# A change to a kernel

A Trainium2 kernel in raw Bass. Each change is traced through the code before it is run; then its result is given, and at the end why.

## The inputs

The reference program's inputs, by name, type and shape:

~~~text
x: float32 [12500, 64]
src: int32 [212500]
dst: int32 [212500]
edge_attr_64: float32 [212500, 64]
edge_type_8: int32 [212500]
L0_gnn_W1: float32 [64, 128]
L0_gnn_b1: float32 [128]
L0_gnn_gamma: float32 [128]
L0_gnn_bn_beta: float32 [128]
L0_gnn_W2: float32 [128, 64]
L0_gnn_b2: float32 [64]
L0_gnn_scale: float32 [1]
L1_gnn_W: float32 [64, 128]
L1_gnn_b: float32 [64]
L2_gnn_W: float32 [64, 64]
L2_gnn_c: float32 [1]
L3_gnn_conv_weights: float32 [8, 4, 64, 16]
L3_gnn_attn_l: float32 [8, 4, 16]
L3_gnn_attn_r: float32 [8, 4, 16]
L3_gnn_h_bias: float32 [64]
~~~

## The kernel

This version passes the check below. Parts that the changes do not touch are left out, as marked.

~~~python
from contextlib import ExitStack
import concourse.bass as bass
from concourse import mybir
F32 = mybir.dt.float32
BF16 = mybir.dt.bfloat16
I32 = mybir.dt.int32
ALU = mybir.AluOpType
ACT = mybir.ActivationFunctionType
AX = mybir.AxisListType.X
N, E, D, H = 12500, 212500, 64, 128
RELS, HEADS, DH = 8, 4, 16
P = 128
NP, NB = 125, 100
# ... lines 14 to 49 left out
HALF = STEPS * W
REL_HEADS = RELS * HEADS
IDX_PIECES = 4
# ... lines 53 to 56 left out
EPS2 = 1e-15
def build(nc, x, src, dst, edge_attr, edge_type, w0a, b0a, gamma, beta, w0b, b0b, scale0,
          w1, b1, w2, c2, w3, al3, ar3, b3, out):
    with ExitStack() as whole:
# ... lines 61 to 84 left out
        def sb(name, shape, dt, ctx=whole):
            return ctx.enter_context(nc.sbuf_tensor(name, shape, dt))
        def counter(names, ctx):
            return [nc.alloc_semaphore(name=n) for n in names.split()]
# ... lines 89 to 97 left out
        X = sb("X", [NP, NB, D], F32)
        Hn = sb("Hn", [NP, NB, D], F32)
        T = sb("T", [NP, NB, D], F32)
        eps5 = sb("eps5", [NP, 1], F32)
        last_edge = sb("last_edge", [P, NB], I32)
        has_edge = sb("has_edge", [NP, NB], F32)
        inv_deg = sb("inv_deg", [NP, NB], F32)
# ... lines 105 to 115 left out
        def bcs(a, at, width=D):
            return a[:, :, None].broadcast_to([NP, at.stop - at.start, width])
# ... lines 118 to 129 left out
        def load_indices(sp, rows, sems, pieces=range(IDX_PIECES)):
# ... lines 131 to 139 left out
            def step(ins):
                count[0] += 1
                ins.then_inc(sem, 1)
                eng.wait_ge(sem, count[0])
            return step
        def layernorm_std(act, small, eps5, var_ready, std_ready, k=1, at=slice(0, NB)):
            act.wait_ge(var_ready, k)
            nc.scalar.activation(small[:, 1, at], small[:, 1, at], ACT.Sqrt, bias=eps5, scale=1.0 / D).then_inc(std_ready, 1)
        def layernorm_relu(dve, step, small, xin, hout, var_ready, std_ready, k=1, at=slice(0, NB)):
            v = nc.vector
            m, r, xa, ha, ta = small[:, 0, at], small[:, 1, at], xin[:, at, :], hout[:, at, :], T[:, at, :]
            step(v.reduce_sum(m, xa, AX))
            step(v.scalar_tensor_tensor(ha, bcs(m, at), -1.0 / D, xa, ALU.mult, ALU.add))
            step(v.tensor_tensor(ta, ha, ha, ALU.mult))
            step(v.reduce_sum(r, ta, AX))
            dve.sem_inc(var_ready, 1)
            dve.wait_ge(std_ready, k)
            step(v.reciprocal(r, r))
            step(v.scalar_tensor_tensor(ha, ha, 0.0, bcs(r, at), ALU.max, ALU.mult))
# ... lines 159 to 173 left out
        with nc.cleanup_on_exit(), ExitStack() as ctx:
# ... lines 175 to 195 left out
            QB = NB // 4
            LN_ACT = 10
            stats = sb("stats", [NP, 2, QB, 6], F32, ctx)
# ... lines 199 to 393 left out
        def slot_free(eng, sem, c, each=1, ago=2):
# ... lines 395 to 403 left out
        def softmax_edges(layer):
# ... lines 405 to 408 left out
            with nc.cleanup_on_exit(), ExitStack() as ctx:
                def psum(name, shape):
                    return ctx.enter_context(nc.psum_tensor(f"{name}_{layer}", shape, F32))
                def buf(name, shape, dt=F32):
                    return sb(f"{name}_{layer}", shape, dt, ctx)
                def sem(name):
                    return nc.alloc_semaphore(name=f"{name}_{layer}")
# ... lines 416 to 478 left out
                with nc.Block() as block:
# ... lines 480 to 749 left out
                    def _(act):
                        a = nc.scalar
                        def widen(c, b, r):
                            act.wait_ge(got_rows[b], r * ROWS + ROWS)
                            slot_free(act, turned, c)
                            for h, at in ((0, 0), (1, HEADS + 2 * D)):
                                ins = a.activation(
# ... lines 757 to 759 left out
                        def move(c, b, r):
                            act.wait_ge(turned, c + 1)
                            if rel:
                                slot_free(act, bent, c, ago=1)
                                a.activation(score_c[:, :], ps_score[:, c % SCORES, :], ACT.Copy).then_inc(moved, 1)
                            else:
                                a.activation(ps_score[:, c % SCORES, :], ps_score[:, c % SCORES, :], ACT.Relu).then_inc(moved, 1)
# ... lines 767 to 771 left out
                        def copy_out(c, b, r):
                            act.wait_ge(back, c + 1)
                            slot_free(act, put[b], r, each=32, ago=1)
                            for j in range(2):
                                ins = a.activation(out_e[:, b, :, :, j * D:(j + 1) * D],
                                                   ps_out[:, j, :].rearrange("p (k h f) -> p h k f", k=TILES, h=HALVES), ACT.Copy)
                            ins.then_inc(copied, 1)
# ... lines 779 to 785 left out
                        else:
                            def low_hots(c, b, r):
                                slot_free(act, counted, c)
                                for g in range(PARTS):
                                    at = g * PC + c
                                    ins = a.activation(hot_low[:, b % 2, g, :], numbers[:, :], ACT.Square, bias=minus_low[:, at:at + 1])
                                ins.then_inc(parted_low, 1)
                                act.wait_ge(parted_low, c + 1)
                                a.activation(hot_low[:, b % 2, :, :], hot_low[:, b % 2, :, :], ACT.Relu, scale=-1.0, bias=1.0).then_inc(lowed, 1)
                            def node_ends(s):
                                if s == STEPS + 3:
                                    act.wait_ge(flipped, 1)
                                    a.activation(upto_t[:, :], ps_upto, ACT.Copy).then_inc(upto_ready, 1)
# ... lines 799 to 802 left out
        def mean_edges():
            with nc.cleanup_on_exit(), ExitStack() as ctx:
                def buf(name, shape, dt=F32):
                    return sb(f"m_{name}", shape, dt, ctx)
                def psum(name, shape):
                    return ctx.enter_context(nc.psum_tensor(f"m_{name}", shape, F32))
                def sem(name):
                    return nc.alloc_semaphore(name=f"m_{name}")
                MOST = -(-PC // PERIOD)
                same_b = buf("same_b", [P, SLOTS, W], BF16)
                rows = buf("rows", [P, SLOTS, TILES, HALVES * D])
                sums = buf("sums", [P, 2, W])
                out_e = buf("out_e", [P, SLOTS, HALVES, TILES, D])
# ... lines 816 to 821 stand in the diff
                low_i = buf("low_i", [P, PC], I32)
                high_i = buf("high_i", [P, 2, PC], I32)
                minus_low = buf("minus_low", [P, PARTS, PC])
                high_f = buf("high_f", [P, PARTS, PC])
# ... lines 826 to 831 left out
                ps_base = psum("ps_base", [P, W])
                ps_columns = psum("ps_columns", [P, W])
                ps_sort = psum("ps_sort", [P, W])
                got_mask, got_rows, put = ([sem(f"{n}{b}") for b in range(SLOTS)] for n in
# ... lines 836 to 843 stand in the diff
                    return (w * PC) // PERIOD
                def of_turn(w):
                    return range(cum(w), cum(w + 1))
                def unrolled(sort, *stages):
# ... lines 848 to 853 left out
                def buffer_free(eng, g, w):
                    before = g * PC + cum(w - 1) if w else (g - 1) * PC + cum(PERIOD - 1)
                    if before > 0:
                        eng.wait_ge(placed, before)
                with nc.Block() as block:
                    @block.sync
                    def _(sp):
                        def load(c, b, r):
                            slot_free(sp, summed, c, ago=SLOTS)
                            sp.sem_inc(issue, 1)
                            for h in range(HALVES):
                                sp.dma_start(same_b[h * D:(h + 1) * D, b, :],
                                             row(same, c + h * STEPS).broadcast_to([D, W])).then_inc(got_mask[b], 16)
                        def store(c, b, r):
                            sp.wait_ge(copied, c + 1)
# ... lines 869 to 874 stand in the diff
                        last_b = sp.value_load(cross_i[0:1, 0:1], min_val=HALF, max_val=EP - 1)
                        sp.dma_start(state_b[:, 0:1], scan1[bass.ds(last_b, 1), :].rearrange("a f -> f a"),
                                     allow_slow_non_contiguous=True).then_inc(got_b, 16)
                        sp.wait_ge(merged, 1)
# ... lines 879 to 895 left out
                    def _(pe):
# ... lines 897 to 908 left out
                        def sort(p, w):
# ... lines 910 to 912 left out
                            pe.wait_ge(marked, g * PERIOD + w + 1)
                            pe.wait_ge(lowered, g * PERIOD + w + 1)
                            if w == 0 and g > 0:
                                pe.wait_ge(emptied, g)
                            for j, n in enumerate(of_turn(w)):
                                nc.tensor.matmul(ps_sort[:, 0:SORTED], hot_low[:, w % 2, j, :], hot_high[:, w % 2, j, :],
                                                 start=n == 0, stop=n == PC - 1).then_inc(placed, 1)
                        unrolled(sort, (0, to_columns), (1, to_rows))
                    @block.scalar
                    def _(act):
# ... lines 923 to 932 left out
                        def keep(g):
                            act.wait_ge(placed, g * PC + PC)
                            a.activation(in_runs[:, g, :], ps_sort[:, 0:SORTED], ACT.Copy).then_inc(emptied, 1)
                        def sort(p, w):
# ... lines 937 to 943 left out
                            for j, n in enumerate(of_turn(w)):
                                ins = a.activation(hot_low[:, w % 2, j, :], numbers[:, :], ACT.Square, bias=minus_low[:, g, n:n + 1])
                            ins.then_inc(squared, 1)
                            act.wait_ge(squared, g * PERIOD + w + 1)
                            for j, n in enumerate(of_turn(w)):
                                at = g * PC + n
                                ins = a.activation(hot_low[:, w % 2, j, :], hot_low[:, w % 2, j, :], ACT.Relu,
                                                   bias=record[:, at:at + 1], scale=slope[:, at:at + 1])
# ... lines 952 to 956 left out
                    def _(dve):
# ... lines 958 to 963 left out
                        v.tensor_copy(ps_columns[:, 0:SORTED], columns[:, :]).then_inc(spread, 1)
                        dve.wait_ge(seeded, 3)
                        dve.wait_ge(spread, 1)
# ... lines 967 to 974 left out
                        def divide(g):
                            count = [0]
                            def step(ins):
                                count[0] += 1
                                ins.then_inc(split, 1)
                                dve.wait_ge(split, g * 5 + count[0])
                            dve.wait_ge(ranked, g * PC + PC)
# ... lines 982 to 987 left out
                        def sort(p, w):
                            g = p - 1
                            if w == 0:
                                if g >= 0:
                                    divide(g)
                                if p < PARTS:
                                    v.tensor_copy(ps_base[:, 0:BLOCKS], base[:, p, :]).then_inc(based, 1)
                                    dve.wait_ge(based, p + 1)
                            if g >= 0:
                                buffer_free(dve, g, w)
                                n0, n1 = cum(w), cum(w + 1)
                                v.tensor_tensor(hot_high[:, w % 2, 0:n1 - n0, :], ps_columns[:, None, 0:SORTED].broadcast_to([P, n1 - n0, SORTED]),
                                                high_f[:, g, n0:n1][:, :, None].broadcast_to([P, n1 - n0, SORTED]),
                                                ALU.is_equal).then_inc(marked, 1)
                            if p < PARTS:
                                for n in of_turn(w):
                                    at = p * PC + n
                                    if at >= 4:
                                        dve.wait_ge(ranked, at - 3)
                                    v.scalar_tensor_tensor(junk[:, at % 4, 0:BLOCKS + n], cat[:, p, 0:BLOCKS + n], cat[:, p, BLOCKS + n:BLOCKS + n + 1],
# ... lines 1008 to 1013 stand in the diff
        def hyperbolic_edges(c_col, inv_sqrt_c):
            with nc.cleanup_on_exit(), ExitStack() as ctx:
                def buf(name, shape, dt=F32):
                    return sb(f"h_{name}", shape, dt, ctx)
                def psum(name, shape):
                    return ctx.enter_context(nc.psum_tensor(f"h_{name}", shape, F32))
                def sem(name):
                    return nc.alloc_semaphore(name=f"h_{name}")
# ... lines 1022 to 1044 left out
                got_near, got_rows, put = ([sem(f"{n}{b}") for b in range(SLOTS)] for n in ("got_near", "got_rows", "put"))
                upright, got_map, placed, spread, cleared, split, compared, turned, moved, expanded, apart, squared, spaced, rooted, bounded, \
                    weighed, messaged, multiplied, ran, u_step, c_turn, d_step, r_step, l_step, issue, issue_a, pe_turn = (sem(n) for n in (
                        "upright got_map placed spread cleared split compared turned moved expanded apart squared spaced rooted bounded "
                        "weighed messaged multiplied ran u_step c_turn d_step r_step l_step issue issue_a pe_turn").split())
                HB = BT // 2
                def halves_of(ps, width):
                    return ps[:, :, 0:HB * width].rearrange("p t (k f) -> p t k f", f=width)
                def by_halves(a):
                    return a.rearrange("p (t k) f -> p t k f", t=2)
                with nc.Block() as block:
                    @block.sync
                    def _(sp):
                        sp.dma_start(block_s[:, :], block_g.rearrange("(a n) -> a n", a=1)).then_inc(got_map, 16)
                        sp.dma_start(goes_on[:, :], goes_g.rearrange("(a n) -> a n", a=1).broadcast_to([P, NT])).then_inc(got_map, 16)
# ... lines 1060 to 1117 left out
                    def _(act):
# ... lines 1119 to 1122 left out
                        def square(c, b, r):
                            act.wait_ge(apart, c + 1)
                            a.activation(diff[:, :, :], diff[:, :, :], ACT.Square).then_inc(squared, 1)
                        def root(c, b, r):
# ... lines 1127 to 1147 left out
                    def _(dve):
# ... lines 1149 to 1155 left out
                            def step(ins):
                                count[0] += 1
                                assert count[0] <= length
                                ins.then_inc(sem, 1)
                                dve.wait_ge(sem, c * length + count[0])
                            return step
                        for t in range(2):
# ... lines 1163 to 1167 left out
                            for h in range(2):
                                m = min(W, n - h * W)
                                ins = v.tensor_copy(rec_i[:, h * W:h * W + m], ps_hot[:, h, 0:m])
# ... lines 1171 to 1177 left out
                        def compare(c, b, r):
                            slot_free(dve, multiplied, c, ago=SLOTS)
                            dve.sem_inc(c_turn, 1)
                            for t in range(2):
                                ins = v.tensor_tensor(hot[:, b, t * HB:(t + 1) * HB, :], ps_place[:, :].rearrange("p (k n) -> p k n", n=P),
# ... lines 1183 to 1235 left out
        GROUP = 4
        GROUPS = NB // GROUP
        DEEP = 4
        QUARTERS = 4
        FIFTHS = 5
        FIFTH = NB // FIFTHS
        def fifth(q):
            return slice(q * FIFTH, (q + 1) * FIFTH)
# ... lines 1244 to 1249 left out
        class Linear:
            def __init__(self, ctx, name, K, M, banks_of=None, tall=None):
# ... lines 1252 to 1258 left out
                else:
                    self.ps_t = ctx.enter_context(nc.psum_tensor(f"{name}_ps_t", [K, 2, 512], F32))
                    self.ps_y = ctx.enter_context(nc.psum_tensor(f"{name}_ps_y", [NP, 2, 2 if self.wide else 1, 512], F32))
# ... lines 1262 to 1302 left out
        def spread_row(a, parts):
            return a.rearrange("(a n) -> a n", a=1).broadcast_to([parts, a.shape[0]])
        def finish_softmax():
            with nc.cleanup_on_exit(), ExitStack() as ctx:
# ... lines 1307 to 1323 left out
                got_w, ran, sq_ready, rooted, u_ready, turned, moved, hidden, biased, mean_ready, var_done, \
                    std_in, std_out, scaled, relued, z_ready, z_taken, var_ready, std_ready, normed, put, a_step = counter(
# ... lines 1326 to 1364 left out
                with nc.Block() as block:
# ... lines 1366 to 1544 left out
                    def _(act):
# ... lines 1546 to 1548 left out
                        for g in range(GROUPS + 1):
# ... lines 1550 to 1556 left out
                            if g >= 1:
                                h = g - 1
                                act.wait_ge(hidden, h + 1)
                                a.activation(Y[:, h * COLS:(h + 1) * COLS], ps_y[:, h % 2, 0:COLS], ACT.Identity,
                                             bias=cols[:, 0:1], accum_out=y_sums[:, h:h + 1]).then_inc(biased, 1)
# ... lines 1562 to 1566 left out
                        a.activation(cols[:, 7:8], cols[:, 7:8], ACT.Identity, bias=eps_h[:, :], scale=1.0 / N).then_inc(var_done, 1)
                        act.wait_ge(var_done, 3)
                        a.activation(cols[:, 4:5], cols[:, 4:5], ACT.Sqrt, bias=cols[:, 7:8], scale=1.0 / N).then_inc(std_out, 1)
                        act.wait_ge(scaled, 1)
                        for q in range(FIFTHS + 2):
                            for z0, z1, _ in (each for each in zgroups if each[2] == q):
                                a.activation(Y[:, z0 * NP:z1 * NP], Y[:, z0 * NP:z1 * NP], ACT.Relu, bias=cols[:, 6:7],
                                             scale=cols[:, 5:6]).then_inc(relued, 1)
                            if q >= 2:
                                layernorm_std(act, small, eps5[:, :], var_ready, std_ready, q - 1, piece(q - 2))
        def atanh_over(dve, step, sem_in, sem_out, k, y, norm, s, out_f, at=slice(0, NB)):
# ... lines 1578 to 1588 left out
            step(v.tensor_tensor(l1, l1, l2, ALU.subtract))
            step(v.tensor_scalar(l1, l1, 0.5, None, ALU.mult))
            step(v.tensor_scalar(q, q, 0.03, None, ALU.is_lt))
            step(v.tensor_tensor(out_f, out_f, l1, ALU.subtract))
            step(v.tensor_tensor(out_f, out_f, q, ALU.mult))
            step(v.tensor_tensor(out_f, out_f, l1, ALU.add))
            step(v.reciprocal(l2, norm))
            step(v.tensor_tensor(out_f, out_f, l2, ALU.mult))
        def logarithms(act, sem_in, sem_out, k, s, at=slice(0, NB)):
            act.wait_ge(sem_in, k)
            nc.scalar.activation(s[:, 1, at], s[:, 0, at], ACT.Ln, bias=1.0)
            nc.scalar.activation(s[:, 2, at], s[:, 0, at], ACT.Ln, bias=1.0, scale=-1.0).then_inc(sem_out, 1)
        def norms(dve, step, src_rows, out_n, sem_in, sem_out, k, at=slice(0, NB)):
            step(nc.vector.tensor_tensor(T[:, at, :], src_rows, src_rows, ALU.mult))
            step(nc.vector.reduce_sum(out_n, T[:, at, :], AX))
            dve.sem_inc(sem_in, 1)
            dve.wait_ge(sem_out, k)
        def clip_norm(step, norm, limit, factor_out, tmp):
            v = nc.vector
            step(v.tensor_scalar(tmp, norm, limit, None, ALU.max))
            step(v.reciprocal(factor_out, tmp))
            step(v.tensor_scalar(factor_out, factor_out, limit, None, ALU.mult))
            step(v.tensor_tensor(norm, norm, factor_out, ALU.mult))
        def finish_mean():
            with nc.cleanup_on_exit(), ExitStack() as ctx:
                TURNS = 3
                RING = TURNS * FIFTH
                G = sb("G1", [NP, RING, 2 * D], F32, ctx)
# ... lines 1617 to 1636 stand in the diff
                    @block.sync
# ... lines 1638 to 1644 stand in the diff
                        load_indices(sp, src3, [got_idx])
                        for h, at in enumerate(halves):
                            sp.wait_ge(tabled, h + 1)
                            for some in (slice(0, EVEN), slice(EVEN, NP)):
                                sp.dma_start(nodes(table2[0:N, :])[some, at, :], table[some, at, :]).then_inc(put, 16)
                        sp.wait_ge(scattered, 16 * PARTS * NK)
                        whole_q, rest_q = NT // P, NT % P
                        sp.dma_start(recs[:, 0:whole_q, :], perm[0:whole_q * P * P // RUN, :].rearrange(
                            "(q t r) a -> t q (r a)", t=P, r=P // RUN)).then_inc(got_rec, 16)
                        sp.dma_start(recs[0:rest_q, whole_q, :], perm[whole_q * P * P // RUN:TRASH, :].rearrange(
                            "(t r) a -> t (r a)", r=P // RUN)).then_inc(got_rec, 16)
                        sp.wait_ge(put, 64)
                        sp.wait_ge(got_rec, 32)
                        sp.wait_ge(got_final, 16)
                        sp.wait_ge(got_idx, 16 * HALVES * IDX_PIECES)
                    @block.gpsimd
                    def _(pool):
                        gather_last(pool, table_p[:, :, 0:D], scan1, gathered, EQUAL)
                        scatter_runs(pool, scattered)
                        for q in range(FIFTHS):
                            pool.wait_ge(gathered[q], 16 * FIFTH)
# ... lines 1666 to 1687 stand in the diff
                            a.activation(tile, tile, ACT.Sqrt).then_inc(root, 1)
                        def tanhs(k, to, of):
                            act.wait_ge(ask_tanh, k)
                            a.activation(to, of, ACT.Tanh).then_inc(tanhed, 1)
                        def keep(lo, hi):
                            for g in range(lo, hi):
                                act.wait_ge(lin2.multiplied, g + 1)
                                a.activation(table[:, g * GROUP:(g + 1) * GROUP, 0:D],
                                             lin2.ps_y[:, g % 2, 0, 0:GROUP * D].rearrange("p (b f) -> p b f", f=D),
                                             ACT.Copy).then_inc(lin2.taken, 1)
                        def project(lo, hi, first):
                            for g in range(lo, hi):
# ... lines 1700 to 1729 stand in the diff
                    def _(dve):
                        v = nc.vector
# ... lines 1732 to 1748 stand in the diff
                            lin1.take(dve, lambda g, y: v.tensor_tensor(
# ... lines 1750 to 1803 stand in the diff
                acc = sb("acc_s", [NP, NB, ACC2], F32, ctx)
                w_p = sb("w3_all", [P, RELS, ROW3], F32, ctx)
                w_all = w_p[0:D, :, :]
                al = sb("al", [D, RELS * HEADS * DH], F32, ctx)
                ar = sb("ar", [D, RELS * HEADS * DH], F32, ctx)
# ... lines 1809 to 1812 left out
                lin3 = Linear(ctx, "lin3", D, RELS * ROW3, tall=P)
                got_acc = counter("n2_got_acc0 n2_got_acc1 n2_got_acc2 n2_got_acc3", ctx)
                got_w, ran, var_ready, std_ready, ask_root, root, ask_tanh, tanhed, ask_exp, exped, h_ready, blank = counter(
                    "n2_got_w n2_ran n2_var_ready n2_std_ready n2_ask_root n2_root n2_ask_tanh n2_tanhed "
                    "n2_ask_exp n2_exped n2_h n2_blank", ctx)
                put = counter("n2_put0 n2_put1 n2_put2 n2_put3", ctx)
                put_v, copied = counter("n2_putv n2_copied", ctx)
                PIECE_ROWS = P // BLOCK_PIECES
                sums_b = sb("sums_b", [BLOCKS, BLOCK_PIECES, PIECE_ROWS * ACC2], F32, ctx)
                got_sums = counter("n2_got_sums0 n2_got_sums1 n2_got_sums2 n2_got_sums3", ctx)
                numbered, kept = counter("n2_numbered n2_kept", ctx)
                EACH = NB // QUARTERS
                den, fac, tmp, zn, th, nf = (s[:, j, :] for j in range(4, 10))
                with nc.Block() as block:
                    @block.sync
                    def _(sp):
                        for r in range(RELS):
                            sp.dma_start(w_all[:, r, HEADS:HEADS + D].rearrange("p (h d) -> p h d", h=HEADS),
                                         w3[r].rearrange("h i d -> i h d")).then_inc(got_w, 16)
                        for t, a in ((al, al3), (ar, ar3)):
                            sp.dma_start(t[:, :], spread_row(a.rearrange("r h d -> (r h d)"), D)).then_inc(got_w, 16)
                        by_block = acc_g.rearrange("(b j n) f -> b j (n f)", b=BLOCKS, j=BLOCK_PIECES)
                        for j in range(BLOCK_PIECES):
                            sp.wait_ge(got_sums[j], 16)
                            for some in (slice(0, BLOCKS - BLOCKS % 16), slice(BLOCKS - BLOCKS % 16, BLOCKS)):
                                sp.dma_start(by_block[some, j, :], sums_b[some, j, :]).then_inc(kept, 16)
                        sp.wait_ge(kept, 32 * BLOCK_PIECES)
# ... lines 1840 to 1910 left out
                    def _(dve):
                        v = nc.vector
                        step = stepper(dve, ran)
                        c_, sc_, isc_, clip_c_ = (c_cols[0:NP, j:j + 1] for j in range(4))
# ... lines 1915 to 1921 left out
                        for q in range(QUARTERS):
# ... lines 1923 to 1925 left out
                            f1, f2, t1, n1 = fac[:, at], nf[:, at], tmp[:, at], zn[:, at]
# ... lines 1927 to 1947 left out
        def finish_relational():
            with nc.cleanup_on_exit(), ExitStack() as ctx:
                G_p = sb("G3", [P, NB, 2 * D], F32, ctx)
                G = G_p[0:NP, :, :]
                b_row = sb("b3_row", [NP, D], F32, ctx)
                gathered = counter("n3_gathered0 n3_gathered1 n3_gathered2 n3_gathered3 n3_gathered4", ctx)
                got_w, ran, done, put = counter("n3_got_w n3_ran n3_done n3_put", ctx)
# ... lines 1955 to 2012 left out
~~~

## The check

Each version is built for the chip and then run in the instruction-level simulator with its race detector on. The run must end, and the outputs must be finite and agree with the reference within bounds. A version can fail by a data race, a semaphore race, a deadlock, NaN or inf, wrong values, a read of memory that it has not written, or a refusal by the build. The simulator fills memory that was never written with NaN and refuses most reads of bytes that still belong to an earlier tile.

## Change 1, to the kernel above

~~~diff
--- before.py
+++ after.py
@@ -816,6 +816,7 @@
                 zeros = buf("zeros", [P, ZERO_ROWS * REL_HEADS])
                 state_b = buf("state_b", [D, 1])
                 joined = buf("joined", [D, 1])
+                b_row = buf("b1_row", [NP, D])
                 junk = buf("junk", [P, 4, BLOCKS + PC])
                 slot_f = buf("slot_f", [P, PARTS, PC])
                 slot_i = buf("slot_i", [P, PC], I32)
@@ -836,8 +837,8 @@
                                                     ("got_mask", "got_rows", "put"))
                 seeded, turned, summed, back, copied, issue, blank, cleared, got_b, merged, put_cross = (sem(n) for n in (
                     "seeded turned summed back copied issue blank cleared got_b merged put_cross").split())
-                named, spread, based, ranked, split, marked, squared, lowered, placed, emptied = (sem(n) for n in (
-                    "named spread based ranked split marked squared lowered placed emptied").split())
+                named, spread, based, ranked, split, marked, squared, lowered, placed, emptied, got_bias, biased = (sem(n) for n in (
+                    "named spread based ranked split marked squared lowered placed emptied got_bias biased").split())
                 END = (STEPS - 1) % 2
                 ROWS = 16 * HALVES * TILES
                 def cum(w):
@@ -869,6 +870,7 @@
                             sp.sem_inc(issue, 1)
                             for h in range(HALVES):
                                 sp.dma_start(edge_rows(scan1, c + h * STEPS), out_e[:, b, h, :, :]).then_inc(put[b], 16)
+                        sp.dma_start(b_row[:, :], spread_row(b1, NP)).then_inc(got_bias, 16)
                         steps(sp, STEPS, (0, load), (3, store))
                         for b in range(SLOTS):
                             sp.wait_ge(put[b], 32 * (STEPS // SLOTS))
@@ -1008,6 +1010,9 @@
                                                            ps_base[:, 0:BLOCKS + n], ALU.is_equal, ALU.mult,
                                                            accum_out=slot_f[:, p, n:n + 1]).then_inc(ranked, 1)
                         unrolled(sort, (0, segment_sums))
+                        dve.wait_ge(got_bias, 16)
+                        v.tensor_tensor(X[:, :, :], X[:, :, :], b_row[:, None, :].broadcast_to([NP, NB, D]), ALU.add).then_inc(biased, 1)
+                        dve.wait_ge(biased, 1)
                         dve.wait_ge(summed, STEPS)
                         dve.wait_ge(got_b, 16)
                         v.tensor_tensor(joined[:, :], sums[0:D, END, W - 1:W], state_b[:, :], ALU.add).then_inc(merged, 1)
@@ -1617,20 +1622,26 @@
                 w_rows = sb("w1_rows", [D, 2 * D], F32, ctx)
                 w_t = sb("w1_t", [2 * D, D], F32, ctx)
                 w_p = sb("w2_s", [D, D], F32, ctx)
-                b_row = sb("b1_row", [NP, D], F32, ctx)
+                eps2_c = sb("eps2_c", [NP, 1], F32, ctx)
+                stats = sb("n1_stats", [NP, FIFTH, 6], F32, ctx)
                 s = sb("s1", [NP, 12, NB], F32, ctx)
                 table_p = sb("table2_s", [P, NB, ROW2], F32, ctx)
                 table = table_p[0:NP, :, :]
                 lin1 = Linear(ctx, "lin1", 2 * D, D)
-                lin2 = Linear(ctx, "lin2", D, D)
+                lin2 = Linear(ctx, "lin2", D, D, banks_of=lin1)
                 ps_w = lin1.ps_t[:, 0, 0:D]
                 gathered = counter("n1_gathered0 n1_gathered1 n1_gathered2 n1_gathered3 n1_gathered4", ctx)
                 got_w, ran, agg_ready, w_turned, w_moved, var_ready, std_ready, ask_root, root, ask_tanh, \
                     tanhed, ask_log, logged, p_ready, put, tabled, c_ready, c_root, scattered = counter(
                         "n1_got_w n1_ran n1_agg n1_wturned n1_wmoved n1_var_ready n1_std_ready n1_ask_root "
                         "n1_root n1_ask_tanh n1_tanhed n1_ask_log n1_logged n1_p n1_put n1_tabled n1_cready n1_croot n1_scattered", ctx)
-                got_final, got_idx, got_rec = counter("n1_got_final n1_got_idx n1_got_rec", ctx)
+                got_final, got_idx, got_rec, kept, normed, scaled, squared, spread, bent, doubled = counter(
+                    "n1_got_final n1_got_idx n1_got_rec n1_kept n1_normed n1_scaled n1_squared n1_spread n1_bent n1_doubled", ctx)
                 nf, s1, tmp, th, np_, s2, k1, tn = (s[:, j, :] for j in range(4, 12))
+                factors = ctx.enter_context(nc.psum_tensor("n1_factors", [NP, 4, P], F32))
+                by_deg, by_k = factors[:, 0, 0:NB], factors[:, 1, 0:NB]
+                less_mean, by_std, by_f, by_p = (factors[:, 2, j * FIFTH:(j + 1) * FIFTH] for j in range(4))
+                by_tanh, by_log = factors[:, 3, 0:NB // 2], factors[:, 3, NB // 2:NB]
                 EACH = GROUPS // FIFTHS
                 halves = [slice(h * NB // 2, (h + 1) * NB // 2) for h in range(2)]
                 with nc.Block() as block:
@@ -1638,7 +1649,6 @@
                     def _(sp):
                         sp.dma_start(w_rows[:, :], w1).then_inc(got_w, 16)
                         sp.dma_start(w_p[:, :], w2).then_inc(got_w, 16)
-                        sp.dma_start(b_row[:, :], spread_row(b1, NP)).then_inc(got_w, 16)
                         sp.dma_start(c_cols[:, 0:1], spread_row(c2, P)).then_inc(got_w, 16)
                         sp.dma_start(final_q[:, :], final_g.rearrange("(b j n) -> b j n", b=BLOCKS, j=BLOCK_PIECES)[:, :, 0],
                                      allow_slow_non_contiguous=True).then_inc(got_final, 16)
@@ -1666,22 +1676,28 @@
                         pool.wait_ge(scattered, 16 * PARTS * NK)
                     @block.tensor
                     def _(pe):
-                        pe.wait_ge(got_w, 64)
+                        pe.wait_ge(got_w, 48)
                         nc.tensor.transpose(ps_w, w_rows[:, :], ident[0:D, 0:D]).then_inc(w_turned, 1)
                         pe.wait_ge(w_moved, 1)
                         for q in range(FIFTHS + 1):
                             if q < FIFTHS:
+                                pe.wait_ge(kept, q + 1)
                                 pe.wait_ge(agg_ready, q + 1)
+                                if q > 1:
+                                    pe.wait_ge(lin2.moved, (q - 1) * EACH)
+                                    pe.wait_ge(lin2.taken, (q - 1) * EACH)
                                 lin1.pe(pe, G, w_t[:, :], q * EACH, (q + 1) * EACH, RING)
                             if q:
                                 pe.wait_ge(p_ready, q)
+                                pe.wait_ge(lin1.moved, min(q + 1, FIFTHS) * EACH)
+                                pe.wait_ge(lin1.taken, min(q + 1, FIFTHS) * EACH)
                                 lin2.pe(pe, G[:, :, 0:D], w_p[:, :], (q - 1) * EACH, q * EACH, RING)
                     @block.scalar
                     def _(act):
                         a = nc.scalar
                         act.wait_ge(w_turned, 1)
                         a.activation(w_t[:, :], ps_w, ACT.Copy).then_inc(w_moved, 1)
-                        act.wait_ge(got_w, 64)
+                        act.wait_ge(got_w, 48)
                         a.activation(c_cols[:, 1:2], c_cols[:, 0:1], ACT.Sqrt).then_inc(c_root, 1)
                         def roots(k, tile):
                             act.wait_ge(ask_root, k)
@@ -1700,30 +1716,49 @@
                                 lin2.act(act, g, g + 1)
                                 if g > first:
                                     keep(g - 1, g)
+                        def keep_rows(q):
+                            a.activation(G[:, fifth(q % TURNS), D:2 * D], Hn[:, fifth(q), :], ACT.Copy).then_inc(kept, 1)
+                        def square(k, to, of):
+                            act.wait_ge(scaled, k)
+                            a.activation(to, of, ACT.Square, bias=eps2_c[:, :]).then_inc(squared, 1)
+                        for q in range(TURNS):
+                            keep_rows(q)
                         lin1.act(act, 0, EACH)
                         for q in range(FIFTHS):
-                            at, more = fifth(q), q + 1 < FIFTHS
+                            at, here, more, first = fifth(q), fifth(q % TURNS), q + 1 < FIFTHS, (q - 1) * EACH
                             if q:
-                                project((q - 1) * EACH, q * EACH - 1, (q - 1) * EACH)
+                                project(first, first + 2, first)
                             layernorm_std(act, s, eps5[:, :], var_ready, std_ready, q + 1, at)
                             if q:
-                                project(q * EACH - 1, q * EACH, (q - 1) * EACH)
-                                keep(q * EACH - 1, q * EACH)
+                                project(first + 2, first + 3, first)
+                            square(2 * q + 1, T[:, at, :], Hn[:, at, :])
+                            if q:
+                                project(first + 3, first + EACH, first)
+                                keep(first + EACH - 1, first + EACH)
                             roots(2 * q + 1, nf[:, at])
                             if more:
                                 lin1.act(act, (q + 1) * EACH, (q + 1) * EACH + 2)
                             tanhs(q + 1, th[:, at], nf[:, at])
                             if more:
                                 lin1.act(act, (q + 1) * EACH + 2, (q + 1) * EACH + 3)
+                            square(2 * q + 2, T[:, at, :], G[:, here, 0:D])
                             roots(2 * q + 2, np_[:, at])
                             if more:
                                 lin1.act(act, (q + 1) * EACH + 3, (q + 2) * EACH)
+                            if 0 < q < TURNS:
+                                keep_rows(q + 2)
                         logarithms(act, ask_log, logged, 1, s)
                         project((FIFTHS - 1) * EACH, FIFTHS * EACH, (FIFTHS - 1) * EACH)
                         keep(FIFTHS * EACH - 1, FIFTHS * EACH)
                         for h, at in enumerate(halves):
+                            q = table[:, at, 0:D]
+                            act.wait_ge(spread, h + 1)
+                            a.activation(T[:, at, :], q, ACT.Square).then_inc(doubled, 1)
                             roots(2 * FIFTHS + 2 * h + 1, tn[:, at])
                             tanhs(FIFTHS + h + 1, th[:, at], tmp[:, at])
+                            act.wait_ge(bent, h + 1)
+                            a.activation(T[:, at, :], q, ACT.Square).then_inc(doubled, 1)
+                            a.activation(Hn[:, at, :], q, ACT.Square, bias=eps2_c[:, :]).then_inc(doubled, 1)
                             roots(2 * FIFTHS + 2 * h + 2, nf[:, at])
                             logarithms(act, ask_log, logged, h + 2, s, at)
                     @block.vector
@@ -1732,17 +1767,40 @@
                         step = stepper(dve, ran)
                         c, sc, isc, clip_c = (c_cols[:, j:j + 1] for j in range(4))
                         c_, sc_, isc_, clip_c_ = (c_cols[0:NP, j:j + 1] for j in range(4))
+                        step(v.memset(eps2_c[:, :], EPS2))
+                        step(v.tensor_tensor(by_deg, inv_deg[:, :], has_edge[:, :], ALU.mult))
                         dve.wait_ge(c_root, 1)
                         step(v.reciprocal(isc, sc))
                         step(v.tensor_scalar(clip_c, isc, CLIP, None, ALU.mult))
-                        step(v.tensor_tensor(k1, inv_deg[:, :], has_edge[:, :], ALU.mult))
-                        step(v.tensor_tensor(X[:, :, :], X[:, :, :], b_row[:, None, :].broadcast_to([NP, NB, D]), ALU.add))
+                        step(v.memset(table[:, :, D + 1], 1.0))
                         def aggregate(q):
                             at, here = fifth(q), fifth(q % TURNS)
-                            step(v.tensor_copy(G[:, here, D:2 * D], Hn[:, at, :]))
                             dve.wait_ge(gathered[q], 16 * FIFTH)
-                            step(v.tensor_tensor(G[:, here, 0:D], table[:, at, 0:D], bcs(k1[:, at], at), ALU.mult))
+                            step(v.tensor_tensor(G[:, here, 0:D], table[:, at, 0:D], bcs(by_deg[:, at], at), ALU.mult))
                             dve.sem_inc(agg_ready, 1)
+                        def normalize(q):
+                            at = fifth(q)
+                            m, r, mid, dev = less_mean, s[:, 1, at], s[:, 0, at], by_std
+                            mean_e, mean_o, m2_e, m2_o = stats[:, :, 1], stats[:, :, 4], stats[:, :, 2], stats[:, :, 5]
+                            for j in range(FIFTH):
+                                ins = v.bn_stats(stats[:, j, :], X[:, q * FIFTH + j, :])
+                            step(ins)
+                            step(v.tensor_tensor(mid, mean_e, mean_o, ALU.subtract))
+                            step(v.tensor_tensor(mid, mid, mid, ALU.mult))
+                            step(v.tensor_tensor(r, m2_e, m2_o, ALU.add))
+                            step(v.scalar_tensor_tensor(r, mid, float(D // 4), r, ALU.mult, ALU.add))
+                            dve.sem_inc(var_ready, 1)
+                            step(v.tensor_tensor(m, mean_e, mean_o, ALU.add))
+                            step(v.scalar_tensor_tensor(Hn[:, at, :], bcs(m, at), -0.5, X[:, at, :], ALU.mult, ALU.add))
+                            dve.wait_ge(std_ready, q + 1)
+                            step(v.reciprocal(dev, r))
+                            step(v.scalar_tensor_tensor(Hn[:, at, :], Hn[:, at, :], 0.0, bcs(dev, at), ALU.max, ALU.mult))
+                            dve.sem_inc(scaled, 1)
+                        def lengths(k, out_n, at):
+                            dve.wait_ge(squared, k)
+                            step(v.reduce_sum(out_n, T[:, at, :], AX))
+                            dve.sem_inc(ask_root, 1)
+                            dve.wait_ge(root, k)
                         aggregate(0)
                         for q in range(FIFTHS):
                             at, here = fifth(q), fifth(q % TURNS)
@@ -1750,54 +1808,60 @@
                                 X[:, g * GROUP:(g + 1) * GROUP, :], X[:, g * GROUP:(g + 1) * GROUP, :],
                                 y[:, 0, 0:GROUP * D].rearrange("p (b f) -> p b f", f=D), ALU.add), q * EACH, (q + 1) * EACH)
                             dve.wait_ge(lin1.taken, (q + 1) * EACH)
-                            layernorm_relu(dve, step, s, X, Hn, var_ready, std_ready, q + 1, at)
+                            normalize(q)
                             if q + 1 < FIFTHS:
                                 aggregate(q + 1)
                             p = G[:, here, 0:D]
-                            step(v.tensor_scalar(p, Hn[:, at, :], EPS2, None, ALU.add))
-                            norms(dve, step, p, nf[:, at], ask_root, root, 2 * q + 1, at)
+                            lengths(2 * q + 1, nf[:, at], at)
                             clip_norm(step, nf[:, at], CLIP, s1[:, at], tmp[:, at])
                             dve.sem_inc(ask_tanh, 1)
                             step(v.reciprocal(tmp[:, at], nf[:, at]))
                             step(v.tensor_tensor(s1[:, at], s1[:, at], tmp[:, at], ALU.mult))
                             dve.wait_ge(tanhed, q + 1)
-                            step(v.tensor_tensor(s1[:, at], s1[:, at], th[:, at], ALU.mult))
-                            step(v.tensor_tensor(p, p, bcs(s1[:, at], at), ALU.mult))
-                            step(v.tensor_scalar(p, p, EPS2, None, ALU.add))
-                            norms(dve, step, p, np_[:, at], ask_root, root, 2 * q + 2, at)
+                            step(v.tensor_tensor(by_f, s1[:, at], th[:, at], ALU.mult))
+                            step(v.scalar_tensor_tensor(p, Hn[:, at, :], EPS2, bcs(by_f, at), ALU.add, ALU.mult))
+                            dve.sem_inc(scaled, 1)
+                            lengths(2 * q + 2, np_[:, at], at)
                             clip_norm(step, np_[:, at], CLIP, s2[:, at], tmp[:, at])
-                            step(v.tensor_tensor(p, p, bcs(s2[:, at], at), ALU.mult))
+                            step(v.tensor_copy(by_p, s2[:, at]))
+                            step(v.scalar_tensor_tensor(p, p, EPS2, bcs(by_p, at), ALU.add, ALU.mult))
                             dve.sem_inc(p_ready, 1)
                         step(v.tensor_scalar(tmp, np_, sc_, None, ALU.mult))
                         atanh_over(dve, step, ask_log, logged, 1, tmp, np_, s, k1)
-                        step(v.tensor_scalar(k1, k1, isc_, None, ALU.mult))
+                        step(v.tensor_scalar(by_k, k1, isc_, None, ALU.mult))
                         for h, at in enumerate(halves):
                             dve.wait_ge(lin2.taken, -(-at.stop // GROUP))
                             q, g = table[:, at, 0:D], table[:, at, D + 2:ROW2]
                             f1, f2, t1, n1, k_ = s1[:, at], s2[:, at], tmp[:, at], tn[:, at], k1[:, at]
-                            step(v.tensor_tensor(q, q, bcs(k_, at), ALU.mult))
-                            norms(dve, step, q, n1, ask_root, root, 2 * FIFTHS + 2 * h + 1, at)
+                            step(v.tensor_tensor(q, q, bcs(by_k[:, at], at), ALU.mult))
+                            dve.sem_inc(spread, 1)
+                            dve.wait_ge(doubled, 3 * h + 1)
+                            step(v.reduce_sum(n1, T[:, at, :], AX))
+                            dve.sem_inc(ask_root, 1)
+                            dve.wait_ge(root, 2 * FIFTHS + 2 * h + 1)
                             clip_norm(step, n1, clip_c_, f1, t1)
                             step(v.tensor_scalar(t1, n1, sc_, None, ALU.mult))
                             dve.sem_inc(ask_tanh, 1)
                             step(v.reciprocal(f2, t1))
                             step(v.tensor_tensor(f1, f1, f2, ALU.mult))
                             dve.wait_ge(tanhed, FIFTHS + h + 1)
-                            step(v.tensor_tensor(f1, f1, th[:, at], ALU.mult))
-                            step(v.tensor_tensor(q, q, bcs(f1, at), ALU.mult))
-                            step(v.tensor_tensor(T[:, at, :], q, q, ALU.mult))
+                            step(v.tensor_tensor(by_tanh, f1, th[:, at], ALU.mult))
+                            step(v.tensor_tensor(q, q, bcs(by_tanh, at), ALU.mult))
+                            dve.sem_inc(bent, 1)
+                            dve.wait_ge(doubled, 3 * h + 2)
                             step(v.reduce_sum(f1, T[:, at, :], AX))
                             step(v.tensor_scalar(f1, f1, c_, None, ALU.mult))
                             step(v.tensor_scalar(table[:, at, D], f1, -1.0, 1.0, ALU.mult, ALU.add))
-                            step(v.tensor_scalar(g, q, EPS2, None, ALU.add))
-                            norms(dve, step, g, nf[:, at], ask_root, root, 2 * FIFTHS + 2 * h + 2, at)
+                            dve.wait_ge(doubled, 3 * h + 3)
+                            step(v.reduce_sum(nf[:, at], Hn[:, at, :], AX))
+                            dve.sem_inc(ask_root, 1)
+                            dve.wait_ge(root, 2 * FIFTHS + 2 * h + 2)
                             clip_norm(step, nf[:, at], CLIP, f1, t1)
                             step(v.tensor_scalar(t1, nf[:, at], sc_, None, ALU.mult))
                             atanh_over(dve, step, ask_log, logged, h + 2, t1, nf[:, at], s, k_, at)
                             step(v.tensor_tensor(f1, f1, k_, ALU.mult))
-                            step(v.tensor_scalar(f1, f1, sc_, None, ALU.mult))
-                            step(v.tensor_tensor(g, g, bcs(f1, at), ALU.mult))
-                            step(v.memset(table[:, at, D + 1], 1.0))
+                            step(v.tensor_scalar(by_log, f1, sc_, None, ALU.mult))
+                            step(v.scalar_tensor_tensor(g, q, EPS2, bcs(by_log, at), ALU.add, ALU.mult))
                             dve.sem_inc(tabled, 1)
         def finish_hyperbolic():
             with nc.cleanup_on_exit(), ExitStack() as ctx:
~~~

### Trace

1. The hunks in order.
- `mean_edges`: buffer `b_row` [NP, D]; semaphores `got_bias`, `biased`; SP loads `b1`; DVE adds `b_row` to all of `X` after `unrolled`.
- `finish_mean` buffers: `b_row` goes; `eps2_c` [NP,1] and `stats` [NP,20,6] come; `lin2` takes `banks_of=lin1`; seven new counters; PSUM `factors` [NP,4,128] with views `by_deg`, `by_k`, `less_mean`, `by_std`, `by_f`, `by_p`, `by_tanh`, `by_log`.
- SP: one `got_w` load fewer. PE and ACT: `got_w` 64 to 48. PE: waits on `kept` and on `moved`, `taken` of both linears.
- ACT: `keep_rows` (`Hn` to `G[.., D:2D]`), `square`, re-split `project`, three Squares per half on `doubled`.
- DVE: `memset(eps2_c)`, `by_deg`, one early memset of column D+1, `normalize` (`bn_stats`), `lengths`, broadcast factors read from PSUM.

2. Bias move. `dve.wait_ge(got_bias, 16)` precedes the read of `b_row`, and `dve.wait_ge(biased, 1)` closes the write of `X` before the block ends. Whether another engine reads `X` inside `mean_edges` lies in omitted lines; no printed line does. `got_w` now counts three DMAs (`w_rows`, `w_p`, `c_cols`), 48, equal to both waits.

3. PSUM space. `lin1.ps_t` [K,2,512] is 2 banks and `ps_y` [NP,2,1,512] is 2 banks. Two such linears fill all 8. With sharing that is 4, and `factors` is 4·128·4 = 2048 bytes, one bank: 5 of 8. The `banks_of` branch is omitted. Views: 4·20 = 80 ≤ 128; `by_tanh` 0:50 and `by_log` 50:100 match a half of 50.

4. Legality of `factors`. Only DVE touches it in printed lines, writes are fp32, and each reader has one PSUM input, for example `scalar_tensor_tensor(Hn, bcs(m), -0.5, X)`. The Trainium skill, PSUM — Partial Sum Buffer, allows VectorE at most one tensor input from PSUM and only 4-byte writes; both hold. Each view is written under `step` before its read: `by_deg` before `aggregate(0)`, `m`, `dev`, `by_f`, `by_p` in the same trip.

5. Shared banks. EACH = 25 // 5 = 5. PE order: lin1(0), lin1(1), lin2(0), lin1(2), lin2(1), … lin1(4), lin2(3), lin2(4). Before lin2(q−1) PE waits for `lin1.moved`, `lin1.taken` ≥ min(q+1,5)·5: 10 at q=1, 25 at q=4 and q=5, all lin1 groups issued so far. Before lin1(q), q>1, it waits for `lin2.*` ≥ (q−1)·5: 5 at q=2, 15 at q=4, all lin2 groups issued so far. `ps_w` is released by `w_moved`. No PE write meets a reader of the other linear.

6. Can these waits form a cycle? lin2(0) needs `lin1.taken` 10, from DVE's `take` at the top of trip 1. That needs lin1(1) multiplied, which needs `agg_ready` 2 (DVE trip 0), `kept` 2 (prologue) and ACT's `lin1.act` for groups 5–9, all in ACT trip 0. ACT trip 1 opens with `project(0,2,0)`, which needs lin2(0), and DVE's `take` waits for nothing in ACT trip 1. lin1(2) needs `lin2.taken` 5: `keep(4,5)` precedes `roots(3)` and `lin1.act(10,12)`. DVE in `lengths(3)` waits for `root` 3 behind these projects, which depend on PE only. lin1(3) needs `kept` 4 (end of ACT trip 1); lin1(4) needs 5 (end of trip 2). The chain advances each trip.

7. `keep_rows` in loop. At q=1, `keep_rows(3)` overwrites slot 0, columns D:2D, read by lin1(0) transposes, which ACT's own waits inside `lin1.act(0,5)` precede (body omitted). lin2 reads only `G[:, :, 0:D]`. It reads `Hn` fifth 3, which `normalize(3)` overwrites after `take(3)`, after lin1(3), after `pe.wait_ge(kept, 4)`. The same chain covers fifths 0–2 and 4. Slot 0, columns 0:D: `aggregate(3)` in DVE trip 2 follows `take(2)`, behind `lin2.moved` ≥ 5.

8. `scaled` and `squared`. DVE raises `scaled` to 2q+1 after the stepped relu and to 2q+2 after the stepped write of `p`; `square` waits for the same numbers. The second `square` rewrites `T[:, at]` after `scaled` 2q+2, which follows the stepped `reduce_sum`. The final in-place scaling of `p` follows `squared` 2q+2. `bias=eps2_c` is read after `scaled` 1, after the stepped memset. One engine increments each counter, in order.

9. The halves. h=0: Square into `T` gives `doubled` 1, DVE waits 1; after `bent` come 2 (`T`) and 3 (`Hn`); waits 3h+2 = 2 and 3h+3 = 3; h=1 gives 4, 5, 6. DVE rescales `q` only after `doubled` 3h+1. `bent` follows the first `reduce_sum`. Between waits 2 and 3 DVE writes column D while ACT reads columns 0:D, disjoint bytes. `Hn` was last read by DVE trip 4 and by `keep_rows(4)`, both before `spread`. ACT reads `q` that its own `keep` wrote, ordered through `lin2.taken` ≥ 13 and `spread`. For h=0, group 12 (blocks 48–51) is included.

10. Column D+1. The memset is stepped before `tabled`. Gathers write `table_p[:, :, 0:D]`, so 64 columns only; column 65 is disjoint in the printed access pattern, and `g` starts at D+2.

11. Values. With 32 even and 32 odd elements, total M2 = M2e + M2o + (32·32/64)(Δmean)² = factor 16 = `D // 4`; mean = (e+o)/2 gives −0.5; `layernorm_std` scales by 1/D. The Trainium skill does not say the layout of `bn_stats`; indices 1, 2, 4, 5 fit count, mean, M2 twice, and the declaration `stats` [NP,2,QB,6] agrees with a width of 6. The 20 `bn_stats` write distinct rows and the last is stepped. `Square(Hn+EPS2)` equals the old p·p; the second is Square(p+EPS2), and `(p+EPS2)·s2` matches. The first two Squares per half carry no bias, as before. `atanh_over` still writes `k1` before `by_k` and `k_` read it. `mid` uses `s[:,0,at]`, rewritten by `atanh_over` later on the same stepped engine.

12. Removed waits. `layernorm_relu` and `norms` took `var_ready`, `std_ready`, `ask_root`, `root`; all are reissued with equal counts (`root` to 14). `Hn` is read by ACT at block start, written in an earlier block, as the removed DVE copy read it.

13. Weighing. No printed line yields a race, cycle or illegal operand. Open points are the omitted `banks_of` branch and the `bn_stats` layout. The riskiest access is PE writing lin2 into lin1's banks, closed by `pe.wait_ge(lin1.taken, min(q + 1, FIFTHS) * EACH)` and its `lin2` counterpart. The forecast is a pass.

Verdict before the run: it passes the check (chance of passing: 77 in 100).

### Result

The version passed the check. It also gave the right result on a Trainium2 chip.

## Why change 1 passed

A near version failed with a data race:

~~~text
PsumBankConflict: PSUM bank conflict (core 0): DVE WRITE(lin1_ps_y) and the earlier PE WRITE(lin1_ps_y) both use PSUM bank 3, partitions 0-31, and nothing orders them: the earlier instruction is PE instruction #9024 and engine DVE is only synchronized with PE instructions through #9020.
Prior Instruction I-46163 :  PE Matmult out=[dt.float32@lin1_ps_y_set+704:[[1024, 125], [1, 64]]] in=[dt.float32@w1_t_set:[[64, 128], [1, 64]], dt.float32@lin1_rows_t_set+875:[[1000, 128], [1, 125]]] start_tensor_calc=True stop_tensor_calc=True tile_size=(128, 128) tile_position=(0, 0)  update:S[lin1_multiplied]++1
[cut]
~~~

From that version to this one (the hunks that bear on the fault; 3 others are left out):

~~~diff
--- before.py
+++ after.py
@@ -1629,5 +1629,5 @@
                 table = table_p[0:NP, :, :]
                 lin1 = Linear(ctx, "lin1", 2 * D, D)
-                lin2 = Linear(ctx, "lin2", D, D)
+                lin2 = Linear(ctx, "lin2", D, D, banks_of=lin1)
                 ps_w = lin1.ps_t[:, 0, 0:D]
                 gathered = counter("n1_gathered0 n1_gathered1 n1_gathered2 n1_gathered3 n1_gathered4", ctx)
@@ -1639,7 +1639,8 @@
                     "n1_got_final n1_got_idx n1_got_rec n1_kept n1_normed n1_scaled n1_squared n1_spread n1_bent n1_doubled", ctx)
                 nf, s1, tmp, th, np_, s2, k1, tn = (s[:, j, :] for j in range(4, 12))
-                free = [ps[:, j, 0, GROUP * D + k * P:GROUP * D + k * P + NB] for ps in (lin1.ps_y, lin2.ps_y)
-                        for j in range(2) for k in range(2)]
-                by_deg, less_mean, by_std, by_f, by_p, by_k, by_tanh, by_log = free
+                factors = ctx.enter_context(nc.psum_tensor("n1_factors", [NP, 4, P], F32))
+                by_deg, by_k = factors[:, 0, 0:NB], factors[:, 1, 0:NB]
+                less_mean, by_std, by_f, by_p = (factors[:, 2, j * FIFTH:(j + 1) * FIFTH] for j in range(4))
+                by_tanh, by_log = factors[:, 3, 0:NB // 2], factors[:, 3, NB // 2:NB]
                 EACH = GROUPS // FIFTHS
                 halves = [slice(h * NB // 2, (h + 1) * NB // 2) for h in range(2)]
@@ -1683,7 +1684,12 @@
                                 pe.wait_ge(kept, q + 1)
                                 pe.wait_ge(agg_ready, q + 1)
+                                if q > 1:
+                                    pe.wait_ge(lin2.moved, (q - 1) * EACH)
+                                    pe.wait_ge(lin2.taken, (q - 1) * EACH)
                                 lin1.pe(pe, G, w_t[:, :], q * EACH, (q + 1) * EACH, RING)
                             if q:
                                 pe.wait_ge(p_ready, q)
+                                pe.wait_ge(lin1.moved, min(q + 1, FIFTHS) * EACH)
+                                pe.wait_ge(lin1.taken, min(q + 1, FIFTHS) * EACH)
                                 lin2.pe(pe, G[:, :, 0:D], w_p[:, :], (q - 1) * EACH, q * EACH, RING)
                     @block.scalar
@@ -1813,11 +1819,11 @@
                             step(v.tensor_tensor(s1[:, at], s1[:, at], tmp[:, at], ALU.mult))
                             dve.wait_ge(tanhed, q + 1)
-                            step(v.tensor_tensor(by_f[:, at], s1[:, at], th[:, at], ALU.mult))
-                            step(v.scalar_tensor_tensor(p, Hn[:, at, :], EPS2, bcs(by_f[:, at], at), ALU.add, ALU.mult))
+                            step(v.tensor_tensor(by_f, s1[:, at], th[:, at], ALU.mult))
+                            step(v.scalar_tensor_tensor(p, Hn[:, at, :], EPS2, bcs(by_f, at), ALU.add, ALU.mult))
                             dve.sem_inc(scaled, 1)
                             lengths(2 * q + 2, np_[:, at], at)
                             clip_norm(step, np_[:, at], CLIP, s2[:, at], tmp[:, at])
-                            step(v.tensor_copy(by_p[:, at], s2[:, at]))
-                            step(v.scalar_tensor_tensor(p, p, EPS2, bcs(by_p[:, at], at), ALU.add, ALU.mult))
+                            step(v.tensor_copy(by_p, s2[:, at]))
+                            step(v.scalar_tensor_tensor(p, p, EPS2, bcs(by_p, at), ALU.add, ALU.mult))
                             dve.sem_inc(p_ready, 1)
                         step(v.tensor_scalar(tmp, np_, sc_, None, ALU.mult))
~~~

The weakest place is the set of PSUM factors that DVE writes while PE runs `lin1`. The rule comes from the Trainium skill, PSUM — Partial Sum Buffer: two engines on one bank and quadrant at once collide even at different columns, so the guard goes by bank. The message applies the same rule.

The near version took `free` from columns 256 and 384 onward of each `ps_y` bank. The PE write in the message starts at 704 = 512 + 192 with rows of 1024, so it covers columns 192 to 255 of `j` = 1. That bank also held `by_std` and `by_f`. The message does not name the DVE instruction. It is likely the write of `by_f` in trip 0: `aggregate(1)` has released `lin1.pe` for groups 5 to 9, group 5 likely lands in that bank, and DVE takes it only in trip 1.

Here `psum_tensor("n1_factors", [NP, 4, P], F32)` is 4·128·4 = 2048 bytes, one bank, used only by DVE in the printed lines. The room comes from `banks_of=lin1`, since two separate linears fill all 8 banks. That sharing is ordered by `pe.wait_ge(lin1.taken, min(q + 1, FIFTHS) * EACH)`, its `moved` twin and the two `lin2` waits under `q > 1`. No run of a version that shares the banks without these waits is shown.

The trace in hindsight. Steps 3 to 5 decided it: one bank for `factors`, DVE its sole user, PE waits around the shared banks. Step 4 never stated the bank-collision rule, and step 13 ranked another access as riskiest.

Step 9 is false in "`Hn` was last read by DVE trip 4 and by `keep_rows(4)`": ACT's last read is `square(9, T[:, at, :], Hn[:, at, :])` in trip 4, still ordered before `spread` through `squared`.

Steps 2, 3, 5 and 7 rested on left-out lines, and step 11 guessed the `bn_stats` layout. The pass and the chip result settle that layout and the PSUM fit; the row of 1024 in the message confirms two banks for `lin1.ps_y`.

To carry over. When a change places DVE scratch in PSUM beside matmul outputs, check which bank each view falls in: unused columns of a bank that PE writes still need an ordering with every PE write there in the same quadrant. When banks are shared to make room, check that PE waits for all readers of the other user before it writes.
